# A change to a kernel

A Trainium2 kernel in raw Bass. Each change is traced through the code before it is run; then its result is given, and at the end why.

## The inputs

From the reference program:

~~~python
kernel_name = 'mk_recurrent_d2_jaxref_r8_048c99'
~~~

The reference program's inputs, by name, type and shape:

~~~text
L0_attn_x: float32 [8, 256, 256]
L0_attn_Wq: float32 [256, 256]
L0_attn_bq: float32 [256]
L0_attn_Wk: float32 [256, 256]
L0_attn_bk: float32 [256]
L0_attn_Wv: float32 [256, 256]
L0_attn_bv: float32 [256]
L0_attn_Wo: float32 [256, 256]
L0_attn_bo: float32 [256]
L0_ffn_router_weight: float32 [8, 256]
L0_ffn_gate_up_proj: float32 [8, 352, 256]
L0_ffn_down_proj: float32 [8, 256, 176]
L0_ffn_sh_gate_w: float32 [704, 256]
L0_ffn_sh_up_w: float32 [704, 256]
L0_ffn_sh_down_w: float32 [256, 704]
L0_ffn_shared_gate_w: float32 [1, 256]
L1_attn_w_qkv: float32 [256, 768]
L1_attn_b_qkv: float32 [768]
L1_attn_w_proj: float32 [256, 256]
L1_attn_b_proj: float32 [256]
L1_ffn_gate_w: float32 [16, 256]
L1_ffn_w1: bfloat16 [16, 176, 256]
L1_ffn_w2: bfloat16 [16, 256, 176]
L1_ffn_w3: bfloat16 [16, 176, 256]
L1_ffn_sw1: bfloat16 [352, 256]
L1_ffn_sw2: bfloat16 [256, 352]
L1_ffn_sw3: bfloat16 [352, 256]
~~~

## The kernel

This version passes the check below. Parts that the changes do not touch are left out, as marked.

~~~python
from contextlib import ExitStack
import concourse.bass as bass
from concourse import mybir
F32 = mybir.dt.float32
F32R = mybir.dt.float32r
BF16 = mybir.dt.bfloat16
F16 = mybir.dt.float16
U32 = mybir.dt.uint32
ALU = mybir.AluOpType
ACT = mybir.ActivationFunctionType
AX = mybir.AxisListType
ds = bass.ds
P = 128
D = 256
KT = D // P
SEQ = 256
CH = 512
TPC = CH // P
H, HD = 16, 16
# ... lines 20 to 34 left out
COUNT_BANK = (6, 3)
MAX_BANK, PROJECT_BANK, TAIL_BANK = 7, (3, 6), 3
# ... lines 37 to 39 left out
NSEQ = 8
SLOPE_ROW, MAX_ROW, ALL_ROWS, BLOCK_ROWS = 96, 99, 101, 109
# ... lines 42 to 44 left out
EXPERTS = (E0, E1)
ROWS = (E0 * INNER, E1 * INNER)
FULL = (ROWS[0] // P, ROWS[1] // P)
SHARED = (6, 3)
HALF = 64
UPPER = slice(HALF, P)
SLOTS = (2 * 2048 // P + E0 - 1, 2 * 2048 // P + E1 - 1)
PIECES = 6
XRING = 8
ROW = 264
UNUSED = 2 * 2048
YRING = 4
RETS = 8
ROUND = 8388608.0
def kv_bank(i, t):
    return 4 + 2 * t if i == 0 and t < 2 else 2 * (t % 2)
def after(n):
    return n + 1
def tile(L, n):
    return n + L * SLOTS[0]
def item(L, n):
    return n + L * 4 * SHARED[0]
def chunk(L, n):
    return n + L * 4
def half(L, n):
    return n + L * 8
def token(L, n):
    return n + L * 16
def once(L, n):
    return n + L
def landings(L, j, ring, total):
# ... lines 76 to 81 stand in the diff
    for s in sems:
        eng.sem_inc(s, 1)
def n_tiles(rows):
    return -(-rows // P)
def two_block_kernel(nc, x_in, cf_in, cb_in, a0_in, c0_in, r0_in, w0_in, a1_in, c1_in, r1_in, w1_in, spread_in, out):
    NCH = x_in.shape[0] // CH
    NTOK = x_in.shape[0] // P
    NT = {0: w0_in.shape[0], 1: w1_in.shape[0]}
    MASKS = 2 * P
    VR = D + E1
    KVR = 2 * D + G0
    WO0 = 512 + KT * KVR
    WO1 = 1024 + KT * VR
    SMAX = max(SLOTS)
    slots_dram = [nc.dram_tensor(f"slots_{L}", (SLOTS[L] * P, (D, ROW)[L]), F32, kind="Internal").ap() for L in range(2)]
    parts_dram = nc.dram_tensor("projection_parts", (NCH, 2, 4, 2, HD, H, SEQ), BF16, kind="Internal").ap()
    slope_rows_dram = nc.dram_tensor("slope_rows", (MAX_ROW - SLOPE_ROW, H, SEQ), BF16, kind="Internal").ap()
    position_rows_dram = nc.dram_tensor("position_rows", (ALL_ROWS - SLOPE_ROW, H, SEQ), BF16, kind="Internal").ap()
    blocks_dram = nc.dram_tensor("block_rows", (2, BLOCK_ROWS - ALL_ROWS, SEQ), BF16, kind="Internal").ap()
    results_dram = nc.dram_tensor("results0", (SLOTS[0] * P, D), F32, kind="Internal").ap()
    returned_dram = nc.dram_tensor("results_by_token", (UNUSED + YRING * P, D), F32, kind="Internal").ap()
    with ExitStack() as ctx:
        def sb(name, shape, dt):
            return ctx.enter_context(nc.sbuf_tensor(name, shape, dt))
        def sem(name):
            return ctx.enter_context(nc.semaphore(name))
        def both(name):
            return sem(f"{name}_0"), sem(f"{name}_1")
        def ring(name, n):
            return [sem(f"{name}_{k}") for k in range(n)]
        PS = [ctx.enter_context(nc.psum_tensor(f"bank{b}", [P, 512], F32)) for b in range(8)]
# ... lines 113 to 173 left out
        kn = tb("kn", [P, TPC, D], F32)
        vo = tb("vo", [P, TPC, 2, VO], F32)
        kvm = tb("kvm", [P, 2, 2, VO], F32)
        den = tb("den", [P, TPC, H, 1], F32)
        rden = tb("rden", [P, TPC, H, 1], F32)
        an = tb("an", [P, TPC, D], F32)
# ... lines 180 to 215 left out
        QS, KS = {}, {}
        gu1 = tb("gu1", [P, KT, 2, ROWS[1]], BF16)
        v1 = tb("v1", [P, TPC, H, 2 * HD], F32)
# ... lines 219 to 271 left out
        scratch = s_free[:, 3 * TPC * D:], s_free[:, 10 * D:]
        top0 = scratch[0][:, 7 * NTOK * E0:7 * NTOK * E0 + NTOK].rearrange("p (t e) -> p t e", e=1)
        routes = (Routing(E0, scratch[0], scratch[0][:, 6 * NTOK * E0:7 * NTOK * E0],
                          s_free[0:1, 2 * TPC * D:2 * TPC * D + own[0]].rearrange("p (t e) -> p t e", e=E0)),
# ... lines 276 to 289 left out
        slots_set, owners_set, scattered = sem("slots_set"), sem("owners_set"), both("rows_scattered")
# ... lines 291 to 301 left out
        s_hh, s_hl, s_down, s_res = sem("shared_hh"), sem("shared_hl"), sem("shared_down"), sem("shared_result")
# ... lines 303 to 362 left out
        def _(sp):
            xv = x_in.rearrange("(t p) d -> p t d", p=P)
            def load_x(c, landed):
                sp.dma_start(x[:, c * TPC:(c + 1) * TPC, :], xv[:, c * TPC:(c + 1) * TPC, :]).then_inc(landed, 16)
# ... lines 367 to 375 left out
            for r in range(2):
                for part in range(2):
                    row = 64 * r + 3 * HD + part
                    sp.dma_start(slopes[slope_rows, part, r * H // 2:(r + 1) * H // 2],
                                 cf_in[row, C_SLOPE:C_SLOPE + H // 2].partition_broadcast(3)).then_inc(biases_and_slopes_landed, 16)
# ... lines 381 to 389 left out
            def first_slots(L):
                sp.wait_ge(scattered[L], 16 * 2 * NTOK)
# ... lines 392 to 496 left out
            sp.wait_ge(combined, NTOK - TPC)
# ... lines 498 to 518 left out
            load_sequence(NSEQ - 1)
            w1_rows = w1_in.rearrange("n p c -> (n p) c")[0:ROWS[1], :].rearrange("(e i) c -> i e c", i=INNER)
            sp.wait_ge(st_ps, after(12 * (NSEQ - 2)))
# ... lines 522 to 531 left out
            for c in range(NCH):
                for r in range(2):
                    row = r * NTOK * P + c * CH
                    sp.dma_start(rets1[:, TPC * c:TPC * c + TPC, r, :],
                                 returned_dram[row:row + CH, :].rearrange("(t p) d -> p t d", p=P))\
# ... lines 537 to 543 left out
        def _(pool):
# ... lines 545 to 564 left out
            pool.affine_select(own_keys, own_keys, [[1, SEQ]], ALU.is_ge, 0.0, base=0, channel_multiplier=-32)\
                .then_inc(rows_set, 1)
            pool.wait_ge(rows_set, 2)
            pool.affine_select(later_keys, later_keys, [[1, SEQ]], ALU.is_ge, -1e30, base=0, channel_multiplier=-32)\
                .then_inc(rows_set, 1)
            pool.wait_ge(rows_set, 4)
            pool.affine_select(own_keys, own_keys, [[-1, SEQ]], ALU.is_ge, 0.0, base=31, channel_multiplier=32)\
                .then_inc(rows_set, 1)
            def scatter_row(L, t, r):
                at = slot_of[:, r * NTOK + t:r * NTOK + t + 1]
                pool.indirect_dma_start(out=slots_dram[L], out_offset=bass.IndirectOffsetOnAxis(ap=at, axis=0),
                                        in_=(xn, xn_rows)[L][:, t, :], in_offset=None).then_inc(scattered[L], 16)
            def scatter(together):
                pool.wait_ge(slots_set, 1)
                pool.wait_ge(s_xn, NTOK)
                for n in range(2 * NTOK):
                    if n and n % together == 0:
                        pool.wait_ge(scattered[0], 16 * n)
                    scatter_row(0, n // 2, n % 2)
            def labels_of(r):
                if r:
                    pool.wait_ge(scattered[1], 16 * NTOK)
                else:
                    pool.wait_ge(slots_set, 2)
                    pool.wait_ge(s_xn, token(1, NTOK))
                    pool.wait_ge(s_zeroed[1], 32 * SLOTS[1])
                pool.wait_ge(labels_set, 2 * r + 1)
                pool.iota(labels[:, :, 0].bitcast(U32), [[P, NTOK]], base=r * NTOK * P,
                          channel_multiplier=1).then_inc(labels_set, 1)
                pool.wait_ge(labels_set, 2 * r + 2)
# ... lines 595 to 603 stand in the diff
            def zero_later_keys(bb, g):
                for part, (done, exps, queries_) in enumerate(((2, exps0, slice(0, P)), (3, exps1, slice(0, P)))):
                    pool.wait_ge(exd, after(12 * bb + 3 * g + done))
                    own = exps[:, g % 2, :, queries_]
                    pool.affine_select(own, own, [[0, 4], [1, P]], ALU.is_ge, 0.0, base=0, channel_multiplier=-1)\
                        .then_inc(exps_masked, 1)
            def low_part(j):
                pool.wait_ge(part_mid, after(j + 1))
                pool.wait_ge(part_low, after(j))
                if j == 6:
                    pool.wait_ge(x_done, 2 * NCH)
                if j == 4:
                    for t in range(NTOK - RETS, NTOK):
                        pool.wait_ge(rets_landed[t % RETS], 2 * landings(0, t, RETS, NTOK))
                pool.tensor_tensor(part_of(j, 2), by_sequence(rest_of(j)), part_of(j, 1), ALU.subtract)\
                    .then_inc(part_low, 1)
            def attention(u):
                for g in range(4):
# ... lines 622 to 630 stand in the diff
                    pool.wait_ge(ys_stored[n], 16 * len(range(n, SLOTS[0], YRING)))
                for t in range(NTOK):
                    if t >= RETS:
                        pool.wait_ge(combined, t - RETS + 1)
                    if t and t % paced == 0:
                        pool.wait_ge(rets_landed[(t - 1) % RETS], 2 * landings(0, t - 1, RETS, NTOK))
                    for r in range(2):
                        at = slot_of[:, r * NTOK + t:r * NTOK + t + 1]
                        pool.indirect_dma_start(out=rets[0][:, t % RETS, r, :], out_offset=None, in_=results_dram,
                                                in_offset=bass.IndirectOffsetOnAxis(ap=at, axis=0))\
                            .then_inc(rets_landed[t % RETS], 16)
            pool.wait_ge(s_xn, NTOK)
            pool.memset(dnh0.bitcast(F32)[:, :, 1, :], 0.0).then_inc(s_zero, 1)
            pool.memset(dnl0.bitcast(F32)[:, :, 1, :], 0.0).then_inc(s_zero, 1)
            pool.wait_ge(s_zeroed[0], 16)
            scatter(8)
            pool.wait_ge(scattered[0], 16 * 2 * NTOK)
            pool.wait_ge(s_ps[0], 2 * NCH)
            pool.memset(hs0[:, :, INNER:D], 0.0).then_inc(pads_set, 1)
            pool.wait_ge(pads_set, 1)
            pool.wait_ge(biases_and_slopes_landed, 112)
            pool.memset(position_row[SLOPE_ROW:ALL_ROWS], 1.0).then_inc(rows_set, 1)
            pool.wait_ge(rows_set, 6)
            pool.tensor_copy(position_row[SLOPE_ROW:MAX_ROW], key_pos[SLOPE_ROW:MAX_ROW]).then_inc(rows_set, 1)
            pool.wait_ge(rows_set, 7)
            pool.wait_ge(slopes_set, 1)
            for a in range(2):
                ins = pool.tensor_copy(slope_row[SLOPE_ROW:MAX_ROW].rearrange("p (t r a) n -> p a t r n", r=2, a=2)[:, a],
                                       slopes[SLOPE_ROW:MAX_ROW, 5, :].rearrange("p (r a t) -> p a t r", r=2, a=2)[:, a]
                                       .unsqueeze(3).to_broadcast([3, H // 4, 2, 64]))
# ... lines 661 to 678 left out
            for u in range(NSEQ):
                attention(u)
            pool.wait_ge(s_ps[1], after(NSEQ))
# ... lines 682 to 688 left out
        def _(pe):
            prime(pe, [s_ps[1], proj_ps, v_ps, sm_ps, mt_ps, st_ps, pv_ps, on_ps, at_ps])
            pe.wait_ge(s_cf, 16)
            def out_projection(L, bank, a, t0, w, acol):
                for t in range(2):
                    for m in range(2):
                        mm = pe.matmul(PS[bank][:, t * D:(t + 1) * D], a[:, m, (t0 + t) * P:(t0 + t + 1) * P],
# ... lines 696 to 698 left out
            def front(L, c, halves=range(KT)):
# ... lines 700 to 702 left out
                if 0 in halves and (L or c):
                    pe.wait_ge(s_xn, token(L, TPC * c + TPC))
# ... lines 705 to 708 left out
                if L and c == 2:
                    pe.wait_ge(s_res, 2 * NCH)
# ... lines 711 to 713 left out
                for k in halves:
                    if L and c == NCH - 1 and k:
                        pe.wait_ge(xt_sb, half(1, 2 * c + 1))
                    elif L and c:
                        pe.wait_ge(xt_sb, half(L, 2 * c - 2 + k + 1))
                    elif c >= 2:
                        pe.wait_ge(xt_sb, half(L, 2 * c - 4 + k + 1))
                    for t in range(TPC):
                        if L == 0 and c == 0 and k == 0:
                            pe.wait_ge(s_xn, t + 1)
                        mm = pe.transpose(PS[banks[k]][:, t * P:(t + 1) * P], xn[:, TPC * c + t, k * P:(k + 1) * P],
                                          ident)
                    mm.then_inc(xt_ps, 1)
            def router(L, c):
# ... lines 728 to 731 left out
                bank = PS[1 if L == 0 else 6 if c < 2 else TAIL_BANK]
                for t in range(TPC * c, TPC * c + TPC):
                    at = t if L == 0 else t % TPC
                    for k in range(KT):
                        w0_ = base + k * (KVR, VR)[L] + D
                        mm = pe.matmul(bank[:, at * n:(at + 1) * n], xt[:, k, t * P:(t + 1) * P],
# ... lines 738 to 740 left out
            def counts(L):
                e, chosen, bank = EXPERTS[L], routes[L].chosen, PS[COUNT_BANK[L]]
# ... lines 743 to 745 left out
                pe.matmul(bank[:, 0:NTOK * e], before_t[:], flat, start=True, stop=False, skip_group_check=True)
                for t in range(NTOK):
                    mm = pe.matmul(bank[:, (t + 1) * e:(NTOK + 1) * e].rearrange("p (t e) -> p t e", e=e), ones_t[:],
# ... lines 749 to 759 left out
            def keys_values(i, t):
                if t < 2:
                    if i == 0:
                        pe.wait_ge(xt_sb, 2 * NCH)
                    elif t == 0:
# ... lines 765 to 767 left out
                elif i:
                    pe.wait_ge(kv_sb, 4 * i + t - 1)
                elif t == 2:
# ... lines 771 to 774 left out
                bank0, tok = kv_bank(i, t), (TPC * i + t) * P
                for bank, c in ((bank0, 0), (bank0 + 1, D + G0)):
                    for k in range(KT):
                        w0_ = 512 + k * KVR + c
                        mm = pe.matmul(PS[bank][:, 0:D], xt[:, k, tok:tok + P], a0[:, w0_:w0_ + D],
# ... lines 780 to 819 left out
                if more:
                    keys_values(i + 1, 0)
                    keys_values(i + 1, 1)
                attended_transposes(i)
                if more:
                    keys_values(i + 1, 2)
                    keys_values(i + 1, 3)
                for b in range(2):
                    pe.wait_ge(aT_sb, 2 * i + b + 1)
                    out_projection(0, 6 + b, aT, 2 * b, a0, WO0)
            def shared_gates(L, k):
                c, n = k // SHARED[L], k % SHARED[L]
                g, u = PS[2 * (k % 2)], PS[2 * (k % 2) + 1]
                if n == 0:
                    pe.wait_ge(xs_hi, chunk(L, c + 1))
                    pe.wait_ge(xs_lo, chunk(L, c + 1))
                if k >= 2:
                    pe.wait_ge(s_h, item(L, k - 1))
                if L == 0 and c == 0:
                    pe.wait_ge(sw_hi, n + 1)
                    pe.wait_ge(sw_lo, n + 1)
                both_ = L == 0 and packed(k)
                for out_, col, ready in ((g, 0, sg_ps), (u, KT * P, su_ps))[0:1 if both_ else 2]:
                    if L == 0:
                        terms = [(swh[n], xx, kt) for kt in range(KT) for xx in (xh0[c % 2], xl0[c % 2])]
                        terms += [(swl[n], xh0[c % 2], kt) for kt in range(KT)]
                    else:
                        terms = [(shared_w[:, n, :], xx[:, c % 2], kt) for kt in range(KT) for xx in (xh16, xl16)]
                    for at, (w, xx, kt) in enumerate(terms):
                        mm = pe.matmul(out_[:], w[:, col + kt * P:col + (kt + 1) * P], xx[:, kt, :],
# ... lines 850 to 856 stand in the diff
                if L:
                    return (shared_d[:, n, :],)
                rows = inner_rows(L, n)
                return swh[n][rows, 2 * KT * P:WCOLS], swl[n][rows, 2 * KT * P:WCOLS]
            def shared_down_high(L, k):
# ... lines 862 to 869 stand in the diff
                        pe.matmul(y_bank(L, c, t), hh[L][inner_rows(L, n), k % 2, t * P:(t + 1) * P], w,
                                  start=(n == 0 and t % 2 == 0 and at == 0), stop=False, skip_group_check=True)
            def add_second_results(c):
                pe.wait_ge(back_landed[c], 32)
                for t in range(TPC):
                    pe.matmul(y_bank(1, c, t), ident, rets1[:, TPC * c + t, 1, :], start=False, stop=False,
                              skip_group_check=True)
            def shared_down_low(L, k):
                c, n = k // SHARED[L], k % SHARED[L]
                if L and c and n == SHARED[L] - 1:
                    add_second_results(c)
                pe.wait_ge(s_hl, item(L, k + 1))
                for t in range(TPC):
                    mm = pe.matmul(y_bank(L, c, t), hl[L][inner_rows(L, n), k % 2, t * P:(t + 1) * P],
                                   down_weights(L, n)[0],
                                   start=False, stop=(n == SHARED[L] - 1), skip_group_check=True)
                mm.then_inc(s_down, 1)
            def shared(L, chunks, between, begun=False, amid=None):
                items = [SHARED[L] * c + n for c in chunks for n in range(SHARED[L])]
                if not begun:
                    shared_gates(L, items[0])
                waiting = None
                for k in items:
                    if k + 1 in items:
                        shared_gates(L, k + 1)
                    if amid:
                        amid(k)
                    if waiting is not None:
# ... lines 898 to 904 stand in the diff
            def rows_in(L, j):
                if j >= 2:
                    pe.wait_ge(xg_lo, tile(L, j - 1))
                pe.wait_ge(xg_landed[j % XRING], landings(L, j, XRING, SLOTS[0]))
                for k in range(KT):
                    mm = pe.transpose(PS[j % 2][:, k * P:(k + 1) * P], xg[:, j % XRING, k * P:(k + 1) * P], ident)
                mm.then_inc(xg_ps, 1)
            def expert_gates(L, j, expert):
                if j >= 2:
                    pe.wait_ge(eh_set, tile(L, j - 1))
                if L == 0 and j == 0:
                    pe.wait_ge(w_lo, 2 * KT)
                pe.wait_ge(xg_hi, tile(L, j + 1))
                pe.wait_ge(xg_lo, tile(L, j + 1))
                out_ = PS[2 + j % 2][:, 0:2 * INNER].rearrange("p (g i) -> p g i", g=2)
                for a, w in ((xgh0, guh0), (xgl0, guh0), (xgh0, gul0)) if L == 0 else ((xgh1, gu1), (xgl1, gu1)):
                    for k in range(KT):
                        mm = pe.matmul(out_, a[:, j % 2, k * P:(k + 1) * P], w[:, k, :, ds(expert * INNER, INNER)],
                                       start=(a is xgh[L] and w is (guh0, gu1)[L] and k == 0),
                                       stop=(k == KT - 1 and (w is gul0 or a is xgl1)))
                mm.then_inc(eg_ps, 1)
            def expert_hT(L, j):
                if j >= 2:
                    pe.wait_ge(et_lo, tile(L, j - 1))
                if j == 0:
                    pe.wait_ge(pads_set, once(L, 1))
                pe.wait_ge(eh_set, tile(L, j + 1))
                for k in range(2):
                    mm = pe.transpose(PS[4 + j % 2][:, k * P:(k + 1) * P], hs[L][:, j % 2, k * P:(k + 1) * P], ident)
                mm.then_inc(et_ps, 1)
# ... lines 935 to 988 left out
            def project(j, bank):
                i, kind, half_ = j // 4, j % 2, j % 4 // 2
                for k in range(KT):
                    w0_ = kind * 512 + k * D + half_ * P
                    mm = pe.matmul(PS[bank][:], a1[:, w0_:w0_ + P], xt[:, k, i * CH:(i + 1) * CH],
# ... lines 994 to 1002 left out
            def scores(bb, p):
                g, part = p // 3, p % 3
                bank, q, k = PS[6 + p % 2], QS[bb % 3][0:MAX_ROW], KS[bb % 3][0:MAX_ROW]
# ... lines 1006 to 1013 left out
                elif p == 1:
# ... lines 1015 to 1018 left out
                for n in range(heads):
                    h = column(4 * g + 2 * (part % 2) + n)
                    pe.matmul(bank[:, n * keys:(n + 1) * keys], q[:, h, qt * P:(qt + 1) * P], k[:, h, 0:keys],
                              start=(n == 0), stop=False, skip_group_check=True)
                pe.matmul(bank[:].rearrange("p (n k) -> p n k", n=heads)[:, :, qt * P:(qt + 1) * P], identb,
# ... lines 1024 to 1030 left out
            def scores_T(bb, g):
# ... lines 1032 to 1036 left out
                for part in range(3):
                    bank = PS[part]
                    heads, queries_, kt = (2, SEQ, 0) if part < 2 else (4, P, 1)
                    pe.wait_ge(exd, after(max(12 * bb + 3 * g + part - 2, 0)))
                    for n in range(heads):
                        h = column(4 * g + 2 * (part % 2) + n)
                        mm = pe.matmul(bank[:, n * queries_:(n + 1) * queries_], k[:, h, kt * P:(kt + 1) * P],
                                       q[:, h, kt * P:SEQ], start=(n == 0), stop=True, skip_group_check=True)
                    mm.then_inc(st_ps, 1)
            def weighted_values(bb, g):
# ... lines 1047 to 1051 left out
                t0 = 2 * (bb % 2)
                for r in range(2):
                    for p in range(2):
                        j = 2 * p + r
                        o_ = PS[4 + g // 2][32 * j:32 * j + 32, (g % 2) * 256:(g % 2) * 256 + 256]
                        pe.matmul(o_, v1[:, t0, 4 * g + j, :], exps0[:, g % 2, j, :], start=(g % 2 == 0), stop=False,
                                  skip_group_check=True)
                        mm = pe.matmul(o_[:, P:2 * P], v1[:, t0 + 1, 4 * g + j, :], exps1[:, g % 2, j, :], start=False,
                                       stop=True, skip_group_check=True)
                mm.then_inc(pv_ps, 1)
            def heads_transposes(bb, qt):
                if qt:
                    pe.wait_ge(ao_ready, after(2 * bb + 1))
                else:
                    pe.wait_ge(ot_sb, after(2 * bb + 2))
                for g in range(4):
                    mm = pe.transpose(PS[TAIL_BANK][:, g * P:(g + 1) * P], ot[:, g, qt * P:(qt + 1) * P], ident)
                mm.then_inc(on_ps, 1)
            def outputs_transposes(bb):
                pe.wait_ge(ao_ready, after(2 * bb + 2))
                for qt in range(2):
                    for m in range(2):
                        mm = pe.transpose(PS[TAIL_BANK][:, (m * 2 + qt) * P:(m * 2 + qt + 1) * P],
                                          ao[:, qt, m * P:(m + 1) * P], ident)
                mm.then_inc(at_ps, 1)
            def outputs(bb):
                pe.wait_ge(at_sb, after(bb + 1))
                out_projection(1, TAIL_BANK, aoT, 0, a1, 1024 + KT * VR)
            def value_bias():
                for m in range(2):
                    w0_ = WO1 + m * D
                    mm = pe.matmul(PS[EARLY_BANK][:, 0:D], c1[:, 4 + m:5 + m].to_broadcast([P, P]), a1[:, w0_:w0_ + D],
                                   start=(m == 0), stop=(m == 1))
                mm.then_inc(vbias_ps, 1)
# ... lines 1086 to 1091 stand in the diff
                j = EARLY.get(k)
                if j is not None:
                    if j == 0:
                        pe.wait_ge(s_a1, 16 * (4 + HD))
                        pe.wait_ge(columns_set, 16)
                    pe.wait_ge(xt_sb, half(1, 2 * (j // 4) + 2))
                    pe.wait_ge(part_rest, after(j))
                    project(j, EARLY_BANK)
                if k == 17:
                    pe.wait_ge(part_rest, after(4))
                    value_bias()
                if k in (21, 22):
                    scores(0, 4 * (k - 21))
                    scores(0, 4 * (k - 21) + 1)
                if k == 23:
                    scores(0, 6)
                    scores(0, 7)
            def first_scores(k):
                if k == 22:
                    scores(0, 2)
                    scores(0, 3)
            shared(0, range(NCH), first_stages, amid=first_scores)
            pe.wait_ge(s_h, SHARED[0] * NCH)
            for p in range(8, 12):
                scores(0, p)
            pe.wait_ge(s_sb[1], after(0))
            values(0)
            for j in (4, 5):
                pe.wait_ge(xt_sb, half(1, 4))
                project(j, BOUNDARY_BANK[j])
# ... lines 1122 to 1126 left out
            def attention(u):
                ahead, done = u + 1 < NSEQ, u >= 1
# ... lines 1129 to 1183 left out
                if ahead:
                    max_transposes(u + 1)
                    if held:
                        outputs(u - 1)
                        if u + 2 < NSEQ:
# ... lines 1189 to 1197 left out
            for u in range(NSEQ):
# ... lines 1199 to 1201 left out
            pe.wait_ge(s_sb[1], after(NSEQ - 1))
            heads_transposes(NSEQ - 1, 0)
            heads_transposes(NSEQ - 1, 1)
            outputs_transposes(NSEQ - 1)
            outputs(NSEQ - 1)
            pe.wait_ge(s_sb[1], after(NSEQ))
# ... lines 1208 to 1211 left out
            pe.wait_ge(s_res, half(1, 2))
# ... lines 1213 to 1222 left out
        def _(act):
# ... lines 1224 to 1226 left out
            def deviation(L, c):
                act.wait_ge(s_mv, chunk(L, c + 1))
                tiles = slice(TPC * c, TPC * c + TPC)
# ... lines 1230 to 1268 left out
                                   ACT.Copy).then_inc(aT_sb, 1)
                if more:
                    relu_keys(i + 1, 2)
                    relu_keys(i + 1, 3)
                weight_high(2 * i + 1 if i < 2 else i + 2)
            def shared_weight_high(n):
                if n == 0:
                    act.wait_ge(raw_landed, 16)
                if n == 1:
                    act.wait_ge(ey_ps, SLOTS[0])
                if n == SHARED[0] - 1:
                    act.wait_ge(last_landed, 32)
                    act.activation(side_by_side(swh[n]), gates_and_ups(raw[n]), ACT.Copy)
                    act.activation(swh[n][UPPER, 2 * KT * P:WCOLS], raw[n][UPPER, 2 * KT * P:WCOLS],
                                   ACT.Copy).then_inc(sw_hi, 1)
                    return
                act.activation(swh[n], raw[n], ACT.Copy).then_inc(sw_hi, 1)
            def high_x(L, c):
                if c >= 2:
                    if L:
                        act.wait_ge(su_ps, 4 * (SHARED[0] - 1) + SHARED[1] * (c - 1))
                    else:
                        act.wait_ge(sg_ps, SHARED[0] * (c - 1))
                act.activation(xh16[:, c % 2] if L else xh0[c % 2], xt[:, :, c * CH:(c + 1) * CH],
                               ACT.Copy).then_inc(xs_hi, 1)
            def gate(L, n):
                if L == 0:
                    act.wait_ge(combined, 2 * n + 2)
                else:
                    act.wait_ge(combined, NTOK + n + 1)
# ... lines 1299 to 1306 stand in the diff
                        for t in range(2):
                            ins = act.activation(xn[:, t0 + t, :], bank[:, t * D:(t + 1) * D], ACT.Identity,
                                                 scale=sgate[:, t0 + t, :])
                    ins.then_inc(s_res, 1)
            def shared(L, chunks, between, amid=None):
                items = [SHARED[L] * c + n for c in chunks for n in range(SHARED[L])]
                def silu(k):
                    act.wait_ge(sg_ps, item(L, k + 1))
                    if L == 0 and packed(k):
                        act.activation(sg0[UPPER, k % 2, :], PS[2 * (k % 2)][0:HALF], ACT.Silu).then_inc(s_silu, 1)
                    else:
                        act.activation(sg[L][:, k % 2, :], PS[2 * (k % 2)][:], ACT.Silu).then_inc(s_silu, 1)
                def high_part(k):
                    act.wait_ge(s_h, item(L, k + 1))
                    if k >= 2:
                        act.wait_ge(s_down, item(L, k - 1))
                    rows = UPPER if L == 0 and packed(k) else slice(0, P)
                    act.activation(hh[L][rows, k % 2, :], hf[L][rows, k % 2, :], ACT.Copy).then_inc(s_hh, 1)
                silu(items[0])
                for k in items:
                    if L == 0 and k + 2 < SHARED[0]:
                        shared_weight_high(k + 2)
                    if k + 1 in items:
                        silu(k + 1)
# ... lines 1331 to 1338 stand in the diff
                    act.wait_ge(xg_ps, tile(L, j + 1))
                    if j >= 2:
                        act.wait_ge(eg_ps, tile(L, j - 1))
                    act.activation(xgh[L][:, j % 2, :], PS[j % 2][:, 0:D], ACT.Copy).then_inc(xg_hi, 1)
                def silu(j):
                    act.wait_ge(eg_ps, tile(L, j + 1))
                    if j >= 2:
                        act.wait_ge(eh_set, tile(L, j - 1))
                    act.activation(gs[L][:, j % 2, :], PS[2 + j % 2][:, 0:INNER], ACT.Silu).then_inc(eg_silu, 1)
                def hT_high(j):
                    act.wait_ge(et_ps, tile(L, j + 1))
                    if j >= 2:
                        act.wait_ge(ey_ps, tile(L, j - 1))
                    act.activation(hth[L][:, j % 2, :], PS[4 + j % 2][:, 0:D], ACT.Copy).then_inc(et_hi, 1)
                def result(j):
                    act.wait_ge(ey_ps, tile(L, j + 1))
                    if L == 0:
                        if j >= YRING:
                            act.wait_ge(ys_stored[j % YRING], 16 * (j // YRING))
                        act.activation(ys0[:, j % YRING, :], PS[6 + j % 2][:, 0:D], ACT.Copy).then_inc(ey_sb, 1)
                    else:
                        if j >= YRING:
                            act.wait_ge(returned[j % YRING], 16 * (j // YRING))
                        act.activation(ys1[:, j % YRING, :], PS[6 + j % 2][:, 0:D], ACT.Identity,
                                       scale=xg_rows[:, j % XRING, D + 1:D + 2]).then_inc(ey_sb, 1)
                for n in range(SLOTS[L] + 3):
                    if n < SLOTS[L]:
                        rows_high(n)
                    if 0 <= n - 1 < SLOTS[L]:
                        silu(n - 1)
# ... lines 1369 to 1378 left out
            def high_part(j, bank):
# ... lines 1380 to 1388 left out
                act.activation(part_of(j, 0), by_sequence(PS[bank][:]), ACT.Identity, bias=c1_heads[:, bias:bias + 1])\
# ... lines 1390 to 1424 left out
            for t in range(TPC):
# ... lines 1426 to 1447 left out
            def values_copy(bb):
                act.wait_ge(v_ps, after(bb + 1))
                act.wait_ge(pv_ps, after(max(4 * bb - 4, 0)))
                t0 = 2 * (bb % 2)
                act.activation(v1[:, t0:t0 + 2, :, 0:HD], PS[TAIL_BANK][:].rearrange("p (t h e) -> p t h e", t=2, h=H),
                               ACT.Copy).then_inc(v_sb, 1)
            def place_maxima(bb):
                act.wait_ge(mt_sb, after(bb + 1))
                for part in range(2):
                    row = MAX_ROW + part
                    act.dma_start(QS[bb % 3][row:row + 1], mT[32 * part:32 * part + H, :])\
# ... lines 1459 to 1464 left out
            def attention(u):
                ahead, done = u + 1 < NSEQ, u >= 1
# ... lines 1467 to 1491 left out
                    if j is None:
                        values_copy(u + 1)
                    else:
                        high_part(j, PROJECT_BANK[0])
                        high_part(j + 1, PROJECT_BANK[1])
                        mid_part(j)
                        mid_part(j + 1)
            deviation(1, NCH - 2)
            values_copy(0)
            high_part(4, BOUNDARY_BANK[4])
            high_part(5, BOUNDARY_BANK[5])
            mid_part(4)
            place_maxima(0)
            x_copies(1, NCH - 2)
            mid_part(5)
            high_part(6, BOUNDARY_BANK[6])
            high_part(7, BOUNDARY_BANK[7])
            gate(0, 2 * NCH - 2)
            mid_part(6)
            gate(0, 2 * NCH - 1)
            mid_part(7)
            for u in range(NSEQ):
                attention(u)
            outputs_copy(NSEQ - 1)
            def nothing(k):
                pass
            def down_weights(k):
                if k < 2:
                    act.wait_ge(s_stage, 192)
                    act.activation(dn1[0][:, 8 * k:8 * k + 4, :], dn_stage[:, 2 * k, :, 0:D], ACT.Copy).then_inc(dn_act, 1)
# ... lines 1522 to 1528 stand in the diff
            def chunk_gates(k):
                if k == 6:
                    high_x(1, 3)
                for n, after_item in enumerate((6, 7, 9, 10, 11)):
                    if k == after_item:
                        gate(1, n)
            experts(1, early_x)
            shared(1, (1, 2, 3), chunk_gates)
            for n in range(5, NTOK // 2):
                gate(1, n)
        @block.vector
        def _(dve):
            prime(dve, [s_sb[1], part_rest, part_low, sm_read, mt_high, mt_sb, ao_ready, div_vec])
            class Steps:
                def __init__(self, sem_, base):
                    self.sem, self.base, self.n = sem_, base, 0
                def __call__(self, ins):
                    self.n += 1
                    ins.then_inc(self.sem, 1)
                    dve.wait_ge(self.sem, after(self.base + self.n))
            def result(L, bb, bank, row):
                dve.wait_ge(s_ps[L], after(bb + 1) if L else bb + 1)
                dve.tensor_tensor(s_[:, 2 * bb:2 * bb + 2, :], PS[bank][:].rearrange("p (t d) -> p t d", t=2),
                                  row.unsqueeze(1).to_broadcast([P, 2, D]), ALU.add).then_inc(s_sb[L], 1)
            def sums(L, c, step):
                if L:
                    dve.wait_ge(x_done, 2 * c + 2)
                else:
                    dve.wait_ge(s_x[c], 16)
                for t in range(TPC * c, TPC * c + TPC):
                    ins = dve.bn_stats(stats[:, t, :], x[:, t, :])
                step(ins)
                for t in range(TPC * c, TPC * c + TPC):
                    ins = dve.bn_aggr(mv[:, t, :], stats[:, t, :])
                ins.then_inc(s_mv, 1)
            def normalise(L, c, step):
                dve.wait_ge(s_sd, chunk(L, c + 1))
                tiles = slice(TPC * c, TPC * c + TPC)
                step(dve.reciprocal(rs[:, tiles], sd[:, tiles]))
                for t in range(TPC * c, TPC * c + TPC):
# ... lines 1569 to 1649 left out
            def add_biases(i, t):
                if i:
                    dve.wait_ge(kvm_ps, 2 * i)
                bank = kv_bank(i, t)
                dve.wait_ge(kv_ps, TPC * i + t + 1)
                dve.tensor_tensor(kn[:, t, :], PS[bank][:, 0:D], r0[:, 0:D], ALU.add)
                dve.tensor_tensor(vo[:, t, :, 0:P], PS[bank + 1][:, 0:D].rearrange("p (m n) -> p m n", m=2),
# ... lines 1657 to 1716 left out
            def shared(L, chunks, between, amid=None):
                items = [SHARED[L] * c + n for c in chunks for n in range(SHARED[L])]
# ... lines 1719 to 1737 left out
                product(items[0])
                for k in items:
                    if L == 0 and k + 2 < SHARED[0]:
                        shared_weight_low(k + 2)
                    if k + 1 in items:
# ... lines 1743 to 1763 left out
                    if j >= 2:
                        dve.wait_ge(ey_ps, tile(L, j - 1))
                    high = hth[L].bitcast(F32)
                    dve.tensor_tensor(htl[L][:, j % 2, 0:P], PS[4 + j % 2][:, 0:P], high[:, j % 2, 0:P], ALU.subtract)
                    dve.tensor_tensor(hth[L][REST_LOW, j % 2, P:D], PS[4 + j % 2][REST, P:D], high[REST, j % 2, P:D],
                                      ALU.subtract).then_inc(et_lo, 1)
                for n in range(SLOTS[L] + 2):
                    if n < SLOTS[L]:
                        rows_low(n)
                    if 0 <= n - 1 < SLOTS[L]:
                        product(n - 1)
                    if 0 <= n - 2:
                        hT_low(n - 2)
                    between(n)
            def combine(t):
                c = t // TPC
                dve.wait_ge(rets_landed[t % RETS], 2 * landings(0, t, RETS, NTOK))
                dve.wait_ge(s_res, 2 * c + (t % TPC) // 2 + 1)
                dve.scalar_tensor_tensor(out=xn[:, t, :], in0=rets0[:, t % RETS, 0, :], scalar=share[:, t, 0:1],
                                         in1=xn[:, t, :], op0=ALU.mult, op1=ALU.add).then_inc(first_added, 1)
                dve.wait_ge(first_added, t + 1)
                dve.scalar_tensor_tensor(out=xn[:, t, :], in0=rets0[:, t % RETS, 1, :], scalar=share[:, t, 1:2],
                                         in1=xn[:, t, :], op0=ALU.mult, op1=ALU.add).then_inc(combined, 1)
            def add_returned(n):
                c, tiles = n // 2, slice(2 * n, 2 * n + 2)
                dve.wait_ge(back_landed[c], 32)
                if c == 0:
                    dve.wait_ge(s_res, half(1, n + 1))
                    dve.tensor_tensor(xn[:, tiles, :], xn[:, tiles, :], rets1[:, tiles, 0, :], ALU.add)\
                       .then_inc(first_added, 1)
                    dve.wait_ge(first_added, NTOK + n + 1)
# ... lines 1795 to 1801 stand in the diff
                dve.wait_ge(gate_set, half(L, n + 1))
                dve.tensor_tensor(xn[:, tiles, :], xn[:, tiles, :], s_[:, tiles, :], ALU.mult).then_inc(gated, 1)
                dve.wait_ge(gated, half(L, n + 1))
                dve.tensor_tensor(x[:, tiles, :], x[:, tiles, :], xn[:, tiles, :], ALU.add).then_inc(x_done, 1)
            def read_logits(c):
                dve.wait_ge(lg_ps, chunk(1, c + 1))
                dve.tensor_copy(routes[1].lg[:, TPC * c:TPC * c + TPC, :].rearrange("p t e -> p (t e)"),
                                PS[6 if c < 2 else TAIL_BANK][:, 0:TPC * E1]).then_inc(lg_read, 1)
            def first_shared_parts(n):
                if n == 0:
                    weight_low(PIECES - 1)
                if n == 6:
                    slope_parts_set(rstep)
                if n == 14:
                    shared_weight_low(0)
                if n == 20:
                    low_x(0, 0)
            front1 = Steps(front_vec, 2 * NCH - 1)
            def rest_part(j, bank):
                bias = 2 * (j % 2) + j % 4 // 2
                dve.wait_ge(part_high, after(j + 1))
                dve.wait_ge(part_low, after(j if j < 4 else j - 1))
                dve.scalar_tensor_tensor(out=by_sequence(rest_of(j)), in0=by_sequence(PS[bank][:]),
                                         scalar=c1_heads[:, bias:bias + 1], in1=part_of(j, 0),
                                         op0=ALU.add, op1=ALU.subtract).then_inc(part_rest, 1)
            def low_part(j):
                dve.wait_ge(part_mid, after(j + 1))
                dve.tensor_tensor(part_of(j, 2), by_sequence(rest_of(j)), part_of(j, 1), ALU.subtract)\
                   .then_inc(part_low, 1)
            def maxima(bb, p):
                heads, h0, qt = (2, 4 * (p // 3) + 2 * (p % 3), 1) if p % 3 < 2 else (4, 4 * (p // 3), 0)
# ... lines 1833 to 1850 left out
            def chunk_before(k):
# ... lines 1852 to 1879 left out
                if n in (1, 2):
                    for t in range(2):
                        combine(TPC * (c - 1) + 2 * (n - 1) + t)
# ... lines 1883 to 1958 left out
            def attention(u):
                ahead, done = u + 1 < NSEQ, u >= 1
# ... lines 1961 to 2008 left out
                if ahead:
# ... lines 2010 to 2015 left out
                    if held:
                        result(1, u - 1, TAIL_BANK, r1[:])
                        if u + 2 < NSEQ:
# ... lines 2019 to 2029 left out
            for u in range(NSEQ):
                attention(u)
            divide(NSEQ - 1, 0)
            divide(NSEQ - 1, 1)
            result(1, NSEQ - 1, TAIL_BANK, r1[:])
# ... lines 2035 to 2073 left out
def kernel(**inp):
# ... lines 2075 to 2079 left out
    a = {k: np.asarray(v) for k, v in inp.items()}
# ... lines 2081 to 2131 left out
    for r in range(2):
        row = 64 * r + 3 * HD
        cf[row:row + 2, C_POS:C_POS + SEQ] = pos
        for j, part in enumerate((slope_h, slope - slope_h)):
            cf[row + j, C_SLOPE:C_SLOPE + H // 2] = part[r::2]
# ... lines 2137 to 2143 left out
    for m, places in enumerate(((0, 2), (1,), (0, 1), (2,))):
        for row in range(128):
            for place in places:
                spread[row, m, row // 32, 64 * (row % 32 // HD) + place * HD + row % HD] = 1
# ... lines 2148 to 2160 left out
~~~

## The check

Each version is built for the chip and then run in the instruction-level simulator with its race detector on. The run must end, and the outputs must be finite and agree with the reference within bounds. A version can fail by a data race, a semaphore race, a deadlock, NaN or inf, wrong values, a read of memory that it has not written, or a refusal by the build. The simulator fills memory that was never written with NaN and refuses most reads of bytes that still belong to an earlier tile.

## Change 1, to the kernel above

~~~diff
--- before.py
+++ after.py
@@ -76,6 +76,10 @@
     return 16 * (j // ring + 1 + L * len(range(j % ring, total, ring)))
 def projected(u):
     return 4 * (u // 2 + 2) + 2 * (u % 2) if u < 4 else None
+def y_banks(L, c):
+    return 4 + 2 * (c % 2 if L else c == 1)
+def run_on(L, k):
+    return L == 1 or k // SHARED[0] < 2
 def column(h):
     return 2 * (h % 8) + h // 8
 def prime(eng, sems):
@@ -595,9 +599,7 @@
                 pool.tensor_copy(labels[:, :, 1], share[:, :, r]).then_inc(labels_set, 1)
                 pool.wait_ge(labels_set, 2 * r + 3)
             def scatter_two(n):
-                if n % NTOK:
-                    pool.wait_ge(scattered[1], 16 * n)
-                else:
+                if n % NTOK == 0:
                     labels_of(n // NTOK)
                 for k in (n, n + 1):
                     scatter_row(1, k % NTOK, k // NTOK)
@@ -622,9 +624,12 @@
                     zero_later_keys(u, g)
                     if u == 0 and g < 2:
                         low_part(6 + g)
-                    if 3 <= u < 7:
-                        scatter_two(2 * (4 * (u - 3) + g))
-                    if u == NSEQ - 1 and g == 0:
+                    turn = 4 * u + g
+                    if 12 <= turn < 20:
+                        scatter_two(2 * (turn - 12))
+                    if 22 <= turn < 30:
+                        scatter_two(2 * (turn - 14))
+                    if u == NSEQ - 1 and g == 2:
                         pool.memset(dn1[1].bitcast(F32), 0.0).then_inc(dn_zero, 1)
             def gather(paced):
                 for n in range(YRING):
@@ -850,7 +855,7 @@
                                        start=(at == 0), stop=(at == len(terms) - 1))
                     mm.then_inc(ready, 1)
             def y_bank(L, c, t):
-                return PS[4 + 2 * (L * c % 2) + t // 2][:, (t % 2) * D:(t % 2 + 1) * D]
+                return PS[y_banks(L, c) + t // 2][:, (t % 2) * D:(t % 2 + 1) * D]
             def inner_rows(L, n):
                 return UPPER if L == 0 and packed(n) else slice(0, P)
             def down_weights(L, n):
@@ -862,8 +867,10 @@
                 c, n = k // SHARED[L], k % SHARED[L]
                 if n == 0 and c == NCH - 1 and L:
                     pe.wait_ge(combined, NTOK + 4)
-                elif n == 0 and c >= 1 + L:
+                elif n == 0 and L and c >= 2:
                     pe.wait_ge(s_res, half(L, 2 * (c - L)))
+                elif n == 0 and c >= 2:
+                    pe.wait_ge(s_res, 2 * c if c == 3 else 2)
                 pe.wait_ge(s_hh, item(L, k + 1))
                 for t in range(TPC):
                     for at, w in enumerate(down_weights(L, n)):
@@ -898,7 +905,7 @@
                         shared_down_low(L, waiting)
                     shared_down_high(L, k)
                     waiting = k
-                    if k == items[-1] or L == 0 and k % SHARED[0] == SHARED[0] - 1:
+                    if k == items[-1] or not run_on(L, k) and k % SHARED[0] == SHARED[0] - 1:
                         shared_down_low(L, k)
                         waiting = None
                     between(k)
@@ -1086,6 +1093,8 @@
             def first_stages(k):
                 c, n = k // SHARED[0] - 2, k % SHARED[0]
                 if c >= 0 and n == 0:
+                    if c == 0:
+                        pe.wait_ge(s_res, 4)
                     front(1, c)
                 if c >= 0 and n == 1:
                     router(1, c)
@@ -1299,8 +1308,10 @@
                 act.activation(xn[:, 2 * n:2 * n + 2, :], xn[:, 2 * n:2 * n + 2, :], ACT.Silu).then_inc(gate_set, 1)
             def shared_result(L, c):
                 act.wait_ge(s_down, item(L, SHARED[L] * (c + 1)))
+                if L:
+                    act.wait_ge(scattered[1], 16 * 2 * NTOK)
                 for b in range(2):
-                    bank, t0 = PS[4 + 2 * (L * c % 2) + b], TPC * c + 2 * b
+                    bank, t0 = PS[y_banks(L, c) + b], TPC * c + 2 * b
                     if L:
                         ins = act.activation(xn[:, t0:t0 + 2, :], bank[:].rearrange("p (t d) -> p t d", t=2), ACT.Copy)
                     else:
@@ -1331,8 +1342,10 @@
                     high_part(k)
                     if amid:
                         amid(k)
-                    if (L == 0 or k < SHARED[1]) and k % SHARED[L] == SHARED[L] - 1:
+                    if (not run_on(L, k) or L and k < SHARED[1]) and k % SHARED[L] == SHARED[L] - 1:
                         shared_result(L, k // SHARED[L])
+                    if L == 0 and k % SHARED[0] == 0 and k and run_on(0, k - 1):
+                        shared_result(0, k // SHARED[0] - 1)
                     between(k)
             def experts(L, between):
                 def rows_high(j):
@@ -1522,7 +1535,6 @@
                 else:
                     high_x(1, 1)
             shared(1, (0,), down_weights)
-            act.wait_ge(scattered[1], 16 * 2 * NTOK)
             def early_x(n):
                 if n == 40:
                     high_x(1, 2)
@@ -1795,7 +1807,7 @@
                     shared_sum, row = xn[:, tiles, :], 1
                 else:
                     dve.wait_ge(s_down, item(1, SHARED[1] * (c + 1)))
-                    shared_sum, row = PS[4 + 2 * (c % 2) + n % 2][:].rearrange("p (t d) -> p t d", t=2), 0
+                    shared_sum, row = PS[y_banks(1, c) + n % 2][:].rearrange("p (t d) -> p t d", t=2), 0
                 dve.tensor_tensor(xn[:, tiles, :], shared_sum, rets1[:, tiles, row, :], ALU.add).then_inc(combined, 1)
             def update_x(L, n):
                 tiles = slice(2 * n, 2 * n + 2)
~~~

### Trace

1. The hunks in order.
   - Helpers: `y_banks(L, c)` gives a base bank, and `run_on(L, k)` is true for layer 1 and for layer 0 items below 12.
   - `scatter_two`: the wait `scattered[1] >= 16*n` goes. `labels_of` stays at n = 0 and n = 16.
   - Pool `attention`: the scatters move to turns 12..19 and 22..29. The `dn1[1]` memset moves from (7, g=0) to (7, g=2).
   - PE `y_bank`: the base now comes from `y_banks`.
   - PE `shared_down_high`: the layer 0 waits on `s_res` change.
   - PE `shared`: the low part of items 5 and 11 moves into the next item's iteration.
   - PE `first_stages`: it waits for `s_res >= 4` before `front(1, 0)`.
   - ScalarE `shared_result`: layer 1 waits for `scattered[1] >= 512`, and the bank comes from `y_banks`.
   - ScalarE `shared`: results 0 and 1 of layer 0 move to items 6 and 12.
   - ScalarE: the `scattered[1]` wait before `experts(1)` goes.
   - DVE `add_returned`: the bank comes from `y_banks(1, c)`.

2. Bank numbers. NTOK is 16 and TPC is 4, so NCH is 4. The old layer 0 base was 4 + 2*(0) = 4 for every chunk. The new bases are 4, 6, 4, 4 for c = 0..3. Layer 1 gives 4, 6, 4, 6, as before, so the DVE hunk changes no address. Only layer 0 chunk 1 moves, to banks 6 and 7.

3. Does something else own banks 6 and 7 when PE writes them at k = 6? `experts(0)` puts results in `PS[6 + j % 2]`, read by ScalarE in `result(j)`. PE at k = 6 passes `pe.wait_ge(s_hh, item(L, k + 1))`, i.e. 7. ScalarE raises that in `high_part(6)`, behind its earlier reads on a queue that the Trainium skill's PSUM page calls strict FIFO. The increment comes with completion of a later instruction on that queue. The layer 0 counts and output projections in bank 6 come before the experts. This closes.

4. Who uses 6 and 7 next? `first_stages` starts layer 1 work at c = k//6 - 2 >= 0, so at k = 12. It now begins with `pe.wait_ge(s_res, 4)`. `shared_result` increments once per b, two per chunk, so 4 means that chunk 1 has been read from 6 and 7. `router(1, 0)` writes bank 6 at k = 13, and scores begin at k = 21. The values of `EARLY` are left out, but `project(0)` waits for `xt_sb` at half(1, 2), which needs `front(1, 0)`. Bank use after k = 12 is covered.

5. Reuse of banks 4 and 5. Chunk 2 starts at k = 12 with the new wait `2 * c if c == 3 else 2`, so 2: chunk 0 has been read. Chunk 3 at k = 18 waits for 6: chunk 2 has been read. Chunk 1 has no wait and uses other banks. Layer 1 with c = 2 still waits for half(1, 2), and c = 3 keeps its `combined` wait. No bank is rewritten under a reader.

6. Accumulation flags. At k = 6 `start` is true for t = 0 (bank 6) and t = 2 (bank 7), each the first matmul there. t = 1 and t = 3 find clear bits and overwrite. `shared_down_low(5)` runs before `shared_down_high(6)` and goes to 4 and 5 through its own c = 0. Item 11 likewise goes to 6 and 7 before item 12 starts banks 4 and 5. The sums are complete.

7. Does the one-item delay make a cycle at k = 6? PE runs gates(7) (`s_h` 6), low(5) (`s_hl` 6, `s_down` becomes 6), then high(6) (`s_hh` 7). ScalarE runs silu(7), high_part(6) (`s_h` 7, `s_down` 5), then `shared_result(0, 0)` (`s_down` 6). ScalarE's high_part(7) needs `s_down` 6, already raised. This does not close a cycle.

8. The same at k = 12. PE runs gates(13), low(11) (`s_down` 12), high(12) (`s_res` 2, `s_hh` 13), then `between(12)` waits for `s_res` 4. ScalarE runs silu(13), high_part(12), then `shared_result(0, 1)` with `s_down` 12, before its own `between(12)`. It needs nothing of `front(1, 0)`. `s_res` reaches 4 and PE goes on.
   - k = 17 and k = 23: `run_on` is false, so PE flushes the low part at the end, and ScalarE takes results 2 and 3 there.
   - k = 18: `run_on(0, 17)` is false, so no result is taken twice. The four results give `s_res` = 8, which `half(1, ...)` builds on.

9. Does DVE wait too early? `combine` sits at n = 1, 2 of the next chunk and asks `s_res` 2*c+1 onward. At k = 7 it needs `shared_result(0, 0)`, whose inputs are `s_h` 7 and `s_hl` 6, made by DVE earlier. Could ScalarE's own `between(5)` need chunk 0 combined? Part of it is left out, but a `combine` at k = 7 follows `product(8)`, which needs silu from ScalarE iteration 7, so a need in `between(5)` would already have been a cycle. This closes as far as the printed lines reach.

10. Scatter counts. Turns 12..19 give n = 0, 2, .., 14; turns 22..29 give 2*8 = 16, .., 30. That is 32 row scatters, 16*32 = 512, the value the waits ask for. At n = 16 `labels_of(1)` waits for `16 * NTOK` = 256 with exactly 16 DMAs issued, so only their full completion meets it. Labels are rewritten by `iota` after that. The partial-count hazard of the Trainium skill's DMA page does not arise, since all the waits are for totals. `labels_set` runs 1, 2, 3, 4, 5 as before.

11. Are more scatters in flight a fault? Up to 16 may be, where layer 0 allows 8. Their destinations are slot rows assigned singly, and the layer 0 form already overlaps such writes. For ring space, 16 * 128 = 2048 row pairs are 32 KiB of 16-byte descriptors per side; 16 partitions at 16 KiB hold 256 KiB. No overflow appears.

12. Who may overwrite `xn_rows` now that the scatters run to turn 29? If `xn` is its first D columns (the declaration is left out), the first layer 1 writer of chunk 0 after the scatters is `shared_result(1, 0)`. Earlier it leaned on Pool pacing for chunk 0; now it waits for `scattered[1] >= 512` itself. Only k = 2 of layer 1 meets the call condition, and it is before `experts(1)`, so the removed wait has its replacement. DVE's chunk 0 write waits for `s_res` half(1, n+1). Chunks 1..3 wait for `back_landed`, which follows the expert results, and those follow the slot reads behind `first_slots(1)`.

13. `slot_of` and `share` are read later. Their declarations are left out. `share` moves only from turn 20 to 22, both in u = 5; `slot_of` moves from u = 6 into u = 7. `result(1, u - 1)` writes `s_` in each u, so a copy in `s_free` would matter. The name serves both layers and is indexed apart from `scratch`, so nothing printed places it there.

14. Does a later scatter block SP? `load_sequence(NSEQ - 1)` must precede `first_slots(1)`: in the old order, too, scores of sequence 7 run ahead during u = 6 while the scatters ended at g = 3. ScalarE and SP then wait only for Pool turn 29, which depends on `exd`. The memset at turn 30 still gives one `dn_zero` and only runs later.

15. Weighing. The riskiest new access is chunk 1's accumulation in banks 6 and 7. It is closed by `s_hh >= 7` before it and by `pe.wait_ge(s_res, 4)` before `front(1, 0)`. The `xn` write during pending scatters is closed by the moved `scattered[1]` wait. What remains is the unseen placement of `slot_of` and the rest of the left-out lines. The forecast is that the version passes.

Verdict before the run: it passes the check (chance of passing: 82 in 100).

### Result

The version passed the check. It also gave the right result on a Trainium2 chip.

## Why change 1 passed

A near version failed with a semaphore race:

~~~text
SemaphoreRace: Pool (I-1020) waits for semaphore $130 rows_scattered_1 >= 32, which can be met by Pool (I-990) (incremented it to 16), Pool (I-993) (incremented it to 32) and also by Pool (I-1010) (incremented it to 80), Pool (I-1013) (incremented it to 96): on hardware the wait may pass after either.
~~~

From that version to this one:

~~~diff
--- before.py
+++ after.py
@@ -600,7 +600,5 @@
                 pool.wait_ge(labels_set, 2 * r + 3)
             def scatter_two(n):
-                if n % NTOK > 4:
-                    pool.wait_ge(scattered[1], 16 * (n - 4))
-                elif n % NTOK == 0:
+                if n % NTOK == 0:
                     labels_of(n // NTOK)
                 for k in (n, n + 1):
@@ -1311,4 +1309,6 @@
             def shared_result(L, c):
                 act.wait_ge(s_down, item(L, SHARED[L] * (c + 1)))
+                if L:
+                    act.wait_ge(scattered[1], 16 * 2 * NTOK)
                 for b in range(2):
                     bank, t0 = PS[y_banks(L, c) + b], TPC * c + 2 * b
@@ -1536,5 +1536,4 @@
                     high_x(1, 1)
             shared(1, (0,), down_weights)
-            act.wait_ge(scattered[1], 16 * 2 * NTOK)
             def early_x(n):
                 if n == 40:
~~~

The place that could most easily break is the counting of `scattered[1]`, which several row scatters now raise while all are in flight. In `scatter_two` only `if n % NTOK == 0: labels_of(n // NTOK)` is left. At n = 16 that waits for `16 * NTOK` = 256, and exactly 16 scatters have been issued, so only all of them can meet it. The other printed waits ask for 512, the full count of 32.

The near version instead had `if n % NTOK > 4: pool.wait_ge(scattered[1], 16 * (n - 4))`. At n = 6 it waits for 32 with six scatters issued, 6 * 16 = 96. The message names that wait (I-1020) and the increments to 16, 32, 80 and 96: I-990, I-993, I-1010 and I-1013. The rule comes from the message and from the Trainium skill's DMA page: DMAs sharing a semaphore finish independently, so a partial count does not say which landed, unless each increment it leaves out is ordered after the wait or after the increments it counts.

Without that pacing, `shared_result` must not write `xn` while rows may still be read. The wait for `16 * 2 * NTOK` now stands there for layer 1, ahead of the write, and replaces the one after `shared(1, (0,), down_weights)`. That `xn_rows` shares bytes with `xn` is likely; its declaration is left out.

The trace in hindsight. The forecast was right. Step 10 decided it: it counted 16 issued scatters against 256 and 32 against 512, and named the partial-count hazard, which the near run then showed. Step 12 found the wait that pays for the lost pacing. Steps 9, 12, 13 and 14 rested partly on left-out lines: part of ScalarE's `between`, what `xn_rows` aliases, where `slot_of` lies, and the SP order. The passing run settles these doubts for the simulator, and the chip run gave the right result too. Step 15 ranked banks 6 and 7 as riskiest, while the near version's failure lay in the scatter pacing.

To carry over. When several DMAs in flight share one semaphore, check that each wait asks for the full count of all DMAs that raise it, or that each increment it does not count is ordered after the wait or after the increments it counts. When pacing waits are removed, check that the first later writer of the source waits for the total.
